# A change to a kernel

A Trainium2 kernel in Tile for eight cores. Each change is traced through the code before it is run; then its result is given, and at the end why.

## The inputs

From the reference program:

~~~python
kernel_name = 'mk_flamingo_gated_d1_seqx_r4_cf25af'
~~~

The reference program's inputs, by name, type and shape, before any split over the cores:

~~~text
x: bfloat16 [16, 512, 256]
ctx_512: bfloat16 [16, 1601, 128]
g_xattn: bfloat16 [1]
g_ffn: bfloat16 [1]
L0_xattn_Wk: bfloat16 [256, 256]
L0_xattn_bk: bfloat16 [256]
L0_xattn_Wq: bfloat16 [256, 256]
L0_xattn_bq: bfloat16 [256]
L0_xattn_Wv: bfloat16 [256, 256]
L0_xattn_bv: bfloat16 [256]
L0_xattn_Wck: bfloat16 [128, 256]
L0_xattn_bck: bfloat16 [256]
L0_xattn_Wcq: bfloat16 [256, 256]
L0_xattn_bcq: bfloat16 [256]
L0_xattn_Wcv: bfloat16 [128, 256]
L0_xattn_bcv: bfloat16 [256]
L0_xattn_Wp: bfloat16 [256, 256]
L0_xattn_bp: bfloat16 [256]
L0_ffn_Wg: bfloat16 [256, 32]
L0_ffn_W1: bfloat16 [32, 256, 128]
L0_ffn_W2: bfloat16 [32, 128, 256]
L0_ffn_W3: bfloat16 [32, 256, 128]
L0_ffn_Ws1: bfloat16 [256, 256]
L0_ffn_Ws2: bfloat16 [256, 256]
L0_ffn_Ws3: bfloat16 [256, 256]
~~~

## The kernel

This version passes the check below.

~~~python
import concourse.bass as bass
import concourse.tile as tile
from concourse import mybir
from concourse.masks import make_identity
from concourse.kernels.custom_comms.mesh import tile_mesh_alltoall_device
F32 = mybir.dt.float32
BF = mybir.dt.bfloat16
I32 = mybir.dt.int32
AF = mybir.ActivationFunctionType
OP = mybir.AluOpType
AX = mybir.AxisListType
PSUM = bass.MemoryType.PSUM
DRAM = bass.MemoryType.DRAM
ET = mybir.EngineType
T, D, NKC, CC, H, E, HID = 512, 256, 1601, 128, 16, 32, 128
NKT = 13
REM = NKC - 12 * 128
TINY = 2.0**-43
BLOCKS = [(0, 0, 256), (0, 256, 256), (1, 0, 256), (1, 256, 128), (1, 384, 128)]
GROUPS = [list(range(8))]
def input_shard_spec():
    return {}
class Unit:
    def __init__(self, gen, now):
        self.gen, self.done = gen, False
        self.now = now
        self.step(now)
    def step(self, now):
        try:
            self.cost, d = next(self.gen)
            self.ready = now + d
        except StopIteration:
            self.done = True
def kernel(tc, ins, outs):
    nc = tc.nc
    V, S, G, PE = nc.vector, nc.scalar, nc.gpsimd, nc.tensor
    out = outs[0]
    pid = nc.partition_id()
    with (
        tc.tile_pool(name="const", bufs=1) as cp,
        tc.tile_pool(name="work", bufs=2) as wk,
        tc.tile_pool(name="probs", bufs=6) as pp,
        tc.tile_pool(name="dram", bufs=5, space=DRAM) as dp,
        tc.tile_pool(name="psS", bufs=3, space=PSUM) as psS,
        tc.tile_pool(name="psA", bufs=1, space=PSUM) as psA,
        tc.tile_pool(name="psM", bufs=1, space=PSUM) as psM,
        tc.manual_schedule(engines={ET.PE, ET.Activation}),
    ):
        wide = [True, 0]
        def misc(dt=F32):
            if wide[0]:
                wide[1] += 1
                if wide[1] % 4:
                    t = psS.tile([128, 1024] if dt == F32 else [128, 2048], dt, name="S", tag="S")
                    return t[:, 0 : 512 if dt == F32 else 1024]
            return psM.tile([128, 512] if dt == F32 else [128, 1024], dt, name="m", tag="m")[:]
        xt, cx = [], []
        for b in range(2):
            t = cp.tile([128, 4, D], BF, name=f"x{b}")
            xt.append(t)
            c = cp.tile([128, NKT, CC], BF, name=f"ctx{b}")
            V.memset(c[:, 12, :], 0.0)
            cx.append(c)
        def load_batch(b):
            src = ins["x"][bass.ds(pid * 2 + b, 1)].rearrange("o (t p) d -> p (o t) d", p=128)
            nc.sync.dma_start(out=xt[b][:], in_=src)
            cs = ins["ctx_512"][bass.ds(pid * 2 + b, 1)]
            nc.sync.dma_start(out=cx[b][:, 0:12, :], in_=cs[:, 0:1536, :].rearrange("o (t p) d -> p (o t) d", p=128))
            nc.sync.dma_start(out=cx[b][0:REM, 12, :], in_=cs[:, 1536:NKC, :].rearrange("o p d -> p (o d)"))
        wraw = {}
        def load_w(nm, q):
            w = ins["L0_xattn_" + nm]
            t = cp.tile([128, w.shape[0] // 128, D], BF, name=nm + "r")
            q.dma_start(out=t[:], in_=w.rearrange("(p c) f -> p c f", p=128))
            wraw[nm] = t
        for nm in ("Wq", "Wk", "Wv"):
            load_w(nm, S)
        load_batch(0)
        for nm in ("Wcq", "Wck", "Wcv"):
            load_w(nm, S)
        brow = cp.tile([6, D], BF, name="brow")
        for i, nm in enumerate(("bq", "bk", "bcq", "bck", "bv", "bcv")):
            S.dma_start(out=brow[i : i + 1, :], in_=ins["L0_xattn_" + nm].rearrange("(o f) -> o f", o=1))
        wp = cp.tile([128, 2, D], BF, name="wp")
        nc.sync.dma_start(out=wp[:], in_=ins["L0_xattn_Wp"].rearrange("(c p) f -> p c f", p=128))
        V.tensor_scalar(wp[:], wp[:], TINY, None, op0=OP.mult)
        bpb = cp.tile([128, D], BF, name="bpb")
        nc.sync.dma_start(out=bpb[:], in_=ins["L0_xattn_bp"].rearrange("(o f) -> o f", o=1).broadcast_to([128, D]))
        gx = cp.tile([128, 2], BF, name="gx")
        nc.sync.dma_start(out=gx[:, 0:1], in_=ins["g_xattn"].rearrange("(o f) -> o f", o=1).broadcast_to([128, 1]))
        nc.sync.dma_start(out=gx[:, 1:2], in_=ins["g_ffn"].rearrange("(o f) -> o f", o=1).broadcast_to([128, 1]))
        wg = cp.tile([128, 2, E], BF, name="wg")
        nc.sync.dma_start(out=wg[:], in_=ins["L0_ffn_Wg"].rearrange("(p c) e -> p c e", p=128))
        load_batch(1)
        w1 = cp.tile([128, E + 2, 2, HID], BF, name="w1")
        w3 = cp.tile([128, E + 2, 2, HID], BF, name="w3")
        w2 = cp.tile([128, E + 2, D], BF, name="w2")
        for s in range(2):
            nc.sync.dma_start(out=w1[:, E + s], in_=ins["L0_ffn_Ws1"][:, s * 128 : s * 128 + 128].rearrange("(p c) h -> p c h", p=128))
            nc.sync.dma_start(out=w3[:, E + s], in_=ins["L0_ffn_Ws3"][:, s * 128 : s * 128 + 128].rearrange("(p c) h -> p c h", p=128))
            nc.sync.dma_start(out=w2[:, E + s], in_=ins["L0_ffn_Ws2"][s * 128 : s * 128 + 128, :])
        for e0 in range(0, E, 8):
            nc.sync.dma_start(out=w1[:, e0 : e0 + 8].rearrange("p e c h -> p e (c h)"), in_=ins["L0_ffn_W1"][e0 : e0 + 8].rearrange("e (p c) h -> p e (c h)", p=128))
            nc.sync.dma_start(out=w3[:, e0 : e0 + 8].rearrange("p e c h -> p e (c h)"), in_=ins["L0_ffn_W3"][e0 : e0 + 8].rearrange("e (p c) h -> p e (c h)", p=128))
            nc.sync.dma_start(out=w2[:, e0 : e0 + 8], in_=ins["L0_ffn_W2"][e0 : e0 + 8].rearrange("e h d -> h e d"))
        ident = cp.tile([128, 128], BF, name="ident")
        make_identity(nc, ident[:])
        tri = cp.tile([128, 2, 128], BF, name="tri")
        G.memset(tri[:], 1.0)
        G.affine_select(out=tri[:], in_=tri[:], pattern=[[0, 2], [1, 128]], compare_op=OP.is_ge, fill=0.0, base=0, channel_multiplier=-1)
        tg = cp.tile([128, 2], F32, name="tg")
        S.activation(tg[:], gx[:], AF.Tanh)
        bpg = cp.tile([128, D], F32, name="bpg")
        G.tensor_scalar(bpg[:], bpb[:], tg[:, 0:1], None, op0=OP.mult)
        bias = cp.tile([128, 2, 6], F32, name="bias")
        for g in range(2):
            mt = misc(BF)
            PE.transpose(mt[:, 0:6], brow[:, g * 128 : (g + 1) * 128], ident[0:6, 0:6])
            V.tensor_copy(bias[:, g, :], mt[:, 0:6])
        bvs = cp.tile([128, 2], F32, name="bvs")
        V.tensor_tensor(bvs[:], bias[:, :, 4], bias[:, :, 5], op=OP.add)
        V.tensor_scalar(bvs[:], bvs[:], 1.0 / TINY, None, op0=OP.mult)
        half = cp.tile([128, 2], F32, name="half")
        hr = cp.tile([128, 4, 2, 16], BF, name="hr")
        G.memset(hr[:], 0.0)
        G.memset(hr[:, :, 0, :], 1.0)
        mt = misc(BF)
        PE.transpose(mt[:, 0:128], hr[:].rearrange("p j s d -> p (j s d)"), ident[:])
        V.tensor_copy(half[:, 0:1], mt[:, 0:1])
        V.tensor_scalar(half[:, 1:2], half[:, 0:1], -1.0, 1.0, op0=OP.mult, op1=OP.add)
        def rsqrt(var, n, nm):
            v = wk.tile([128, n], F32, name="rsv" + nm)
            V.tensor_scalar(v[:], var, 1e-5, None, op0=OP.add)
            ti = wk.tile([128, n], I32, name="rsi" + nm)
            V.tensor_scalar(ti[:], v[:].bitcast(I32), 1, None, op0=OP.logical_shift_right)
            y = wk.tile([128, n], F32, name="rsy" + nm)
            V.tensor_scalar(y[:].bitcast(I32), ti[:], -1.0, float(0x5F3759DF), op0=OP.mult, op1=OP.add)
            a = wk.tile([128, n], F32, name="rsa" + nm)
            for _ in range(4):
                V.tensor_tensor(a[:], y[:], y[:], op=OP.mult)
                V.tensor_tensor(a[:], a[:], v[:], op=OP.mult)
                V.tensor_scalar(a[:], a[:], -0.5, 1.5, op0=OP.mult, op1=OP.add)
                V.tensor_tensor(y[:], y[:], a[:], op=OP.mult)
            return y
        def layernorm(src, n, nm):
            mv = wk.tile([128, n, 2], F32, name="mv" + nm)
            for t in range(n):
                st = wk.tile([128, 6], F32, name="st" + nm)
                V.bn_stats(st[:], src(t))
                V.bn_aggr(mv[:, t, :], st[:])
            r = rsqrt(mv[:, :, 1], n, nm)
            xn = wk.tile([128, n, D], BF, name="xn" + nm, bufs=1)
            for t in range(n):
                V.tensor_scalar(xn[:, t, :], src(t), mv[:, t, 0:1], r[:, t : t + 1], op0=OP.subtract, op1=OP.mult)
            return xn
        kT, kcT, vS, vC, qT, qcT = {}, {}, {}, {}, {}, {}
        done = set()
        def project(b):
            xn = layernorm(lambda t: xt[b][:, t, :], 4, "a")
            xT = wk.tile([128, 2, T], BF, name="xT", bufs=1)
            kT[b] = cp.tile([128, 2, T], BF, name=f"kT{b}")
            qT[b] = cp.tile([128, 4, T], BF, name=f"qT{b}")
            qcT[b] = cp.tile([128, 4, T], BF, name=f"qcT{b}")
            kcT[b] = cp.tile([128, 2, NKT * 128], BF, name=f"kcT{b}")
            vS[b] = cp.tile([128, 4, H, 17], BF, name=f"vS{b}")
            vC[b] = cp.tile([128, NKT, H, 17], BF, name=f"vC{b}")
            G.memset(vS[b][:, :, :, 16:17], TINY)
            G.memset(vC[b][:, 0:12, :, 16:17], TINY)
            G.memset(vC[b][:, 12, :, 16:17], 0.0)
            G.memset(vC[b][0:REM, 12, :, 16:17], TINY)
            yield 560, 6000
            mt = misc(BF)
            mv_ = mt.rearrange("p (c t) -> p c t", c=2)
            for t in range(4):
                for c in range(2):
                    PE.transpose(mv_[:, c, t * 128 : (t + 1) * 128], xn[:, t, :].rearrange("p (d c) -> p c d", c=2)[:, c, :], ident[:])
            V.tensor_copy(xT[:], mv_)
            yield 540, 1200
            def proj(nm, g):
                mt = misc()
                for c in range(2):
                    PE.matmul(mt, wraw[nm][:, c, g * 128 : (g + 1) * 128], xT[:, c, :], start=(c == 0), stop=(c == 1))
                return mt
            def qp(dst, nm, bi, g):
                mt = proj(nm, g)
                for s_ in range(2):
                    V.tensor_scalar(dst[:, 2 * g + s_, :], mt, bias[:, g, bi : bi + 1], half[:, s_ : s_ + 1], op0=OP.add, op1=OP.mult)
                done.add((nm, b, g))
            def kp(g):
                mt = proj("Wk", g)
                V.tensor_scalar(kT[b][:, g, :], mt, bias[:, g, 1:2], None, op0=OP.add)
                done.add(("Wk", b, g))
            ctxT = wk.tile([128, NKT * 128], BF, name="ctxT", bufs=1)
            def cT(k0):
                n = min(4, NKT - k0)
                mt = misc(BF)
                for k in range(n):
                    PE.transpose(mt[:, k * 128 : (k + 1) * 128], cx[b][:, k0 + k, :], ident[:])
                V.tensor_copy(ctxT[:, k0 * 128 : (k0 + n) * 128], mt[:, 0 : n * 128])
            def kc(g, k0):
                n = min(4, NKT - k0)
                mt = misc()
                PE.matmul(mt[:, 0 : n * 128], wraw["Wck"][:, 0, g * 128 : (g + 1) * 128], ctxT[:, k0 * 128 : (k0 + n) * 128], start=True, stop=True)
                V.tensor_scalar(kcT[b][:, g, k0 * 128 : (k0 + n) * 128], mt[:, 0 : n * 128], bias[:, g, 3:4], None, op0=OP.add)
                for k in range(k0, k0 + n):
                    done.add(("Wck", b, g, k))
            def vc(k0):
                n = min(2, NKT - k0)
                mt = misc()
                for k in range(n):
                    PE.matmul(mt[:, k * 256 : k * 256 + 256], ctxT[:, (k0 + k) * 128 : (k0 + k + 1) * 128], wraw["Wcv"][:, 0, :], start=True, stop=True)
                V.tensor_copy(vC[b][:, k0 : k0 + n, :, 0:16].rearrange("p t h d -> p (t h) d"), mt[:, 0 : n * 256].rearrange("p (th d) -> p th d", d=16))
                for k in range(k0, k0 + n):
                    done.add(("Wcv", b, k))
            qp(qT[b], "Wq", 0, 0)
            yield 540, 1500
            kp(0)
            yield 280, 1000
            cT(0)
            yield 540, 800
            qp(qcT[b], "Wcq", 2, 0)
            yield 280, 1500
            kc(0, 0)
            for t2 in range(2):
                yield 540, 1000
                mt = misc()
                for t in range(2):
                    for c in range(2):
                        PE.matmul(mt[:, t * 256 : t * 256 + 256], xT[:, c, (t2 * 2 + t) * 128 : (t2 * 2 + t + 1) * 128], wraw["Wv"][:, c, :], start=(c == 0), stop=(c == 1))
                V.tensor_copy(vS[b][:, t2 * 2 : t2 * 2 + 2, :, 0:16].rearrange("p t h d -> p (t h) d"), mt.rearrange("p (th d) -> p th d", d=16))
                done.add(("Wv", b, t2 * 2))
                done.add(("Wv", b, t2 * 2 + 1))
            for k0 in range(0, NKT, 4):
                if k0:
                    yield 280, 1000
                    cT(k0)
                    yield 280, 800
                    kc(0, k0)
                for k in range(k0, min(NKT, k0 + 4), 2):
                    yield 280, 1000
                    vc(k)
            yield 540, 1000
            qp(qT[b], "Wq", 0, 1)
            yield 540, 1500
            kp(1)
            yield 540, 1000
            qp(qcT[b], "Wcq", 2, 1)
            for k0 in range(0, NKT, 4):
                yield 280, 1000
                kc(1, k0)
        now = [0.0]
        units = []
        proj_units = {}
        def add_unit(gen):
            u = Unit(gen, now[0])
            units.append(u)
            return u
        def run_units(budget, span):
            end = now[0] + span
            while True:
                for u in units:
                    if not u.done and u.ready <= now[0] and u.cost <= budget:
                        budget -= u.cost
                        u.step(now[0] + 600)
                        break
                else:
                    break
            now[0] = end
            units[:] = [u for u in units if not u.done]
        def need(key):
            u = proj_units[key[1]]
            while key not in done:
                u.step(now[0])
                now[0] += 600
        steps, cur, w = [], [], 0
        for bi, (b, q0, Q) in enumerate(BLOCKS):
            for g in range(4):
                segs = [(0, kt, max(0, kt * 128 - q0)) for kt in range((q0 + Q) // 128)] + [(1, kt, 0) for kt in range(NKT)]
                for si, (sc, kt, lo) in enumerate(segs):
                    last = si == len(segs) - 1
                    while lo < Q:
                        n = min(Q - lo, 512 - w)
                        dg = sc == 0 and q0 + lo == kt * 128
                        cur.append((bi, g, sc, kt, lo, n, w, dg, last and lo + n == Q, si == 0 and lo == 0))
                        w += n
                        lo += n
                        if w == 512:
                            steps.append(cur)
                            cur, w = [], 0
        if cur:
            steps.append(cur)
        yqs = {}
        x2s = {}
        def normalise(bi, g, acc):
            b, q0, Q = BLOCKS[bi]
            n = Q // 128
            if g == 0:
                yqs[bi] = wk.tile([128, n, D], BF, name=f"yq{n}")
            rc = wk.tile([128, 2, 2, 4], F32, name="rc")
            V.reciprocal(rc[:, 0:n], acc[:, 0:n, :, :, 16])
            ty = wk.tile([128, 2, 2, 4, 16], F32, name="ty")
            V.tensor_tensor(ty[:, 0:n].rearrange("p a b c d -> p (a b c) d"), acc[:, 0:n, :, :, 0:16].rearrange("p a b c d -> p (a b c) d"), rc[:, 0:n].rearrange("p a b c -> p (a b c)").unsqueeze(2).broadcast_to([128, n * 8, 16]), op=OP.mult)
            for t in range(n):
                dst = yqs[bi][:, t, :].rearrange("p (g r s d) -> p g s r d", g=2, r=4, s=2)[:, g // 2, g % 2]
                V.tensor_tensor(dst, ty[:, t, 0], ty[:, t, 1], op=OP.add)
            if g == 3:
                add_unit(post(bi))
        def emit_S(st):
            sp = [psS.tile([128, 1024], F32, name="S", tag="S")[:].rearrange("p (h q) -> p h q", h=2) for _ in range(2)]
            for bi, g, sc, kt, lo, n, off, dg, last, first in st:
                b, q0, Q = BLOCKS[bi]
                need(("Wq" if sc == 0 else "Wcq", b, g // 2))
                need(("Wk", b, g // 2) if sc == 0 else ("Wck", b, g // 2, kt))
            for bi, g, sc, kt, lo, n, off, dg, last, first in st:
                b, q0, Q = BLOCKS[bi]
                kk, qq = (kT, qT) if sc == 0 else (kcT, qcT)
                for j in range(4):
                    r = 32 * j
                    PE.matmul(sp[j // 2][:, j % 2, off : off + n], kk[b][r : r + 32, g // 2, kt * 128 : (kt + 1) * 128], qq[b][r : r + 32, g, q0 + lo : q0 + lo + n], start=True, stop=True)
            return sp
        def emit_exp(st, sp):
            W = st[-1][6] + st[-1][5]
            Ps = []
            for hp in range(2):
                P = pp.tile([128, 2, 512], BF, name="P")
                Ps.append(P)
                S.activation(P[:, :, 0:W], sp[hp][:, :, 0:W], AF.Exp, scale=0.25)
            for s in st:
                if s[7]:
                    for P in Ps:
                        G.tensor_tensor(P[:, :, s[6] : s[6] + 128], P[:, :, s[6] : s[6] + 128], tri[:], op=OP.mult)
            return Ps
        avq = []
        accs = {}
        def emit_AV():
            while avq:
                (bi, g, sc, kt, lo, n, off, dg, last, first), Ps = avq.pop(0)
                b, q0, Q = BLOCKS[bi]
                need(("Wv" if sc == 0 else "Wcv", b, kt))
                if first:
                    accs[0] = psA.tile([128, 2, 2, 4, 17], F32, name="acc")
                vv = vS if sc == 0 else vC
                for i in range(n // 128):
                    for j in range(4):
                        PE.matmul(accs[0][:, lo // 128 + i, sc, j, :], Ps[j // 2][:, j % 2, off + i * 128 : off + (i + 1) * 128], vv[b][:, kt, 8 * (g // 2) + 2 * j + g % 2, :], start=(first and i == 0 and j == 0), stop=(last and i == n // 128 - 1), skip_group_check=True)
                if last:
                    normalise(bi, g, accs[0])
                    return
        macc = cp.tile([128, E], F32, name="macc")
        G.memset(macc[:], 0.0)
        def post(bi):
            b, q0, Q = BLOCKS[bi]
            n = Q // 128
            yq = yqs[bi]
            xb = wk.tile([128, n, D], F32, name=f"xb{n}")
            for t in range(n):
                G.tensor_tensor(xb[:, t, :], xt[b][:, q0 // 128 + t, :], bpg[:], op=OP.add)
            yield 80 * 2 * n, 1200
            yT = wk.tile([128, 2, Q], BF, name=f"yT{n}")
            mt = misc(BF)
            for t in range(n):
                for c in range(2):
                    PE.transpose(mt[:, c * Q + t * 128 : c * Q + (t + 1) * 128], yq[:, t, c * 128 : (c + 1) * 128], ident[:])
            for c in range(2):
                V.tensor_scalar(yT[:, c, :], mt[:, c * Q : (c + 1) * Q], bvs[:, c : c + 1], None, op0=OP.add)
            yield 280 * n, 1000
            x2 = cp.tile([128, n, D], F32, name=f"x2_{bi}")
            mt = misc()
            for t in range(n):
                for c in range(2):
                    PE.matmul(mt[:, t * D : (t + 1) * D], yT[:, c, t * 128 : (t + 1) * 128], wp[:, c, :], start=(c == 0), stop=(c == 1))
            V.scalar_tensor_tensor(x2[:], mt[:, 0 : n * D].rearrange("p (t d) -> p t d", d=D), tg[:, 0:1], xb[:], op0=OP.mult, op1=OP.add)
            xn = layernorm(lambda t: x2[:, t, :], n, f"f{n}")
            yield 80 * 2 * n, 5500
            xT2 = cp.tile([128, 2, Q], BF, name=f"xT2_{bi}")
            mt = misc(BF)
            for t in range(n):
                for c in range(2):
                    PE.transpose(mt[:, c * Q + t * 128 : c * Q + (t + 1) * 128], xn[:, t, :].rearrange("p (d c) -> p c d", c=2)[:, c, :], ident[:])
            V.tensor_copy(xT2[:], mt[:, 0 : 2 * Q].rearrange("p (c q) -> p c q", c=2))
            yield 60 * n, 900
            mt = misc()
            for t in range(n):
                for c in range(2):
                    PE.matmul(mt[:, t * E : (t + 1) * E], xT2[:, c, t * 128 : (t + 1) * 128], wg[:, c, :], start=(c == 0), stop=(c == 1))
            lg = wk.tile([128, n, E], F32, name=f"lg{n}")
            V.tensor_copy(lg[:], mt[:, 0 : n * E].rearrange("p (t e) -> p t e", e=E))
            mx = wk.tile([128, n, 8], F32, name=f"mx{n}")
            ng = wk.tile([128, n], F32, name=f"ng{n}")
            for t in range(n):
                V.max(mx[:, t, :], lg[:, t, :])
            V.tensor_scalar(ng[:], mx[:, :, 0], -1.0, None, op0=OP.mult)
            yield 0, 1500
            ex = wk.tile([128, n, E], F32, name=f"ex{n}")
            sm = wk.tile([128, n], F32, name=f"sm{n}")
            for t in range(n):
                S.activation(ex[:, t, :], lg[:, t, :], AF.Exp, bias=ng[:, t : t + 1], accum_out=sm[:, t : t + 1])
            wv = wk.tile([128, n, E], BF, name=f"wv{n}")
            rs = wk.tile([128, n], F32, name=f"rs{n}")
            V.reciprocal(rs[:], sm[:])
            for t in range(n):
                V.tensor_copy(mx[:, t, 4:8], mx[:, t, 0:1].broadcast_to([128, 4]))
                rp = wk.tile([128, E], F32, name="rp")
                V.match_replace(rp[:], mx[:, t, :], lg[:, t, :], 3.0e38)
                mk = wk.tile([128, E], F32, name="mk")
                V.tensor_tensor(mk[:], rp[:], lg[:, t, :], op=OP.not_equal)
                G.tensor_tensor(macc[:], macc[:], mk[:], op=OP.add)
                V.scalar_tensor_tensor(wv[:, t, :], ex[:, t, :], rs[:, t : t + 1], mk[:], op0=OP.mult, op1=OP.mult)
            yield 80 * n, 3000
            wT = wk.tile([E, Q], BF, name=f"wT{n}")
            mw = misc(BF)
            for t in range(n):
                PE.transpose(mw[0:E, t * 128 : (t + 1) * 128], wv[:, t, :], ident[:])
            V.tensor_copy(wT[:], mw[0:E, 0:Q])
            wd = dp.tile([E, Q], BF, name=f"wd{bi}", bufs=1)
            nc.sync.dma_start(out=wd[:], in_=wT[:])
            x2s[bi] = (x2, xT2, wd)
        def ffn(bi):
            b, q0, Q = BLOCKS[bi]
            x2, xT2, wd = x2s[bi]
            n = Q // 128
            wbt = wk.tile([128, E * 256], BF, name="wb", bufs=1)
            wb = wbt[:, 0 : E * Q].rearrange("p (e q) -> p e q", e=E)
            nc.sync.dma_start(out=wbt[:, 0 : E * Q], in_=wd[:].rearrange("(o e) q -> o (e q)", o=1).broadcast_to([128, E * Q]))
            y = psA.tile([128, 2, D], F32, name="y", tag="acc")
            order = [E, E + 1] + list(range(E))
            for i, e in enumerate(order):
                h = misc()
                for k, w in enumerate((w1, w3)):
                    for c in range(2):
                        PE.matmul(h[:, k * 256 : k * 256 + Q], w[:, e, c, :], xT2[:, c, :], start=(c == 0), stop=(c == 1))
                th = wk.tile([128, Q], BF, name=f"th{n}", bufs=3)
                S.activation(th[:], h[:, 0:Q], AF.Tanh, scale=0.5)
                u = wk.tile([128, Q], BF, name=f"u{n}", bufs=3)
                V.scalar_tensor_tensor(u[:], th[:], 1.0, h[:, 0:Q], op0=OP.add, op1=OP.mult)
                v = wk.tile([128, Q], BF, name=f"v{n}", bufs=3)
                V.scalar_tensor_tensor(v[:], u[:], 0.5, h[:, 256 : 256 + Q], op0=OP.mult, op1=OP.mult)
                if e < E:
                    gm = wk.tile([128, Q], BF, name=f"g{n}", bufs=3)
                    G.tensor_tensor(gm[:], v[:], wb[:, e, :], op=OP.mult)
                else:
                    gm = v
                for t in range(n):
                    PE.matmul(y[:, t, :], gm[:, t * 128 : (t + 1) * 128], w2[:, e, :], start=(i == 0 and t == 0), stop=(i == E + 1), skip_group_check=True)
            send(bi, y)
        sndt = cp.tile([128, 8 * 256], BF, name="snd")
        G.memset(sndt[:], 0.0)
        def send(bi, y):
            b, q0, Q = BLOCKS[bi]
            x2 = x2s[bi][0]
            n = Q // 128
            snd = sndt[:].rearrange("p (r f) -> p r f", r=8)
            for t in range(n):
                rcvt = wk.tile([128, 8 * 256], BF, name="rcv", bufs=1)
                rcv = rcvt[:].rearrange("p (r f) -> p r f", r=8)
                V.scalar_tensor_tensor(snd[:, 0, :], y[:, t, :], tg[:, 1:2], x2[:, t, :], op0=OP.mult, op1=OP.add)
                tile_mesh_alltoall_device(tc, rcv, snd, replica_groups=GROUPS)
                nc.sync.dma_start(out=out.rearrange("(r b) q d -> b q r d", b=2)[b, q0 + t * 128 : q0 + (t + 1) * 128], in_=rcv)
        proj_units[0] = Unit(project(0), 0.0)
        sp = emit_S(steps[0])
        Ps = emit_exp(steps[0], sp)
        add_unit(proj_units[0].gen and iter(()))
        units.append(proj_units[0])
        wide[0] = False
        for i in range(len(steps)):
            prev = (steps[i], Ps)
            if i + 1 < len(steps):
                if any(BLOCKS[s[0]][0] == 1 for s in steps[i + 1]) and 1 not in proj_units:
                    proj_units[1] = add_unit(project(1))
                sp = emit_S(steps[i + 1])
            emit_AV()
            avq += [(s, Ps) for s in steps[i]]
            if proj_units[0].done and 1 not in proj_units:
                proj_units[1] = add_unit(project(1))
            run_units(800, 1808)
            if i + 1 < len(steps):
                Ps = emit_exp(steps[i + 1], sp)
        while avq:
            emit_AV()
        wide[0] = True
        while units:
            u = units[0]
            if u.done:
                units.pop(0)
            else:
                u.step(now[0])
        for bi in range(len(BLOCKS)):
            ffn(bi)
~~~

## The check

Each version is built for the chip and then run in the instruction-level simulator with its race detector on. The run must end, and the outputs must be finite and agree with the reference within bounds. A version can fail by a data race, a semaphore race, a deadlock, NaN or inf, wrong values, a read of memory that it has not written, or a refusal by the build. The simulator fills memory that was never written with NaN and refuses most reads of bytes that still belong to an earlier tile. Tile gives a tile its slot at its first write; tiles of one tag take their slots in the order in which the code first writes them, while other ready work may be reordered; a deadlock over slots is found when the kernel is built.

## Change 1, to the kernel above

~~~diff
--- before.py
+++ after.py
@@ -44,7 +44,7 @@
         tc.tile_pool(name="psS", bufs=3, space=PSUM) as psS,
         tc.tile_pool(name="psA", bufs=1, space=PSUM) as psA,
         tc.tile_pool(name="psM", bufs=1, space=PSUM) as psM,
-        tc.manual_schedule(engines={ET.PE, ET.Activation}),
+        tc.manual_schedule(engines={ET.PE, ET.Activation, ET.DVE}),
     ):
         wide = [True, 0]
         def misc(dt=F32):
@@ -63,9 +63,11 @@
             cx.append(c)
         def load_batch(b):
             src = ins["x"][bass.ds(pid * 2 + b, 1)].rearrange("o (t p) d -> p (o t) d", p=128)
-            nc.sync.dma_start(out=xt[b][:], in_=src)
+            nc.sync.dma_start(out=xt[b][:, 0:2], in_=src[:, 0:2])
+            nc.sync.dma_start(out=xt[b][:, 2:4], in_=src[:, 2:4])
             cs = ins["ctx_512"][bass.ds(pid * 2 + b, 1)]
-            nc.sync.dma_start(out=cx[b][:, 0:12, :], in_=cs[:, 0:1536, :].rearrange("o (t p) d -> p (o t) d", p=128))
+            for k0, k1 in ((0, 4), (4, 12)):
+                nc.sync.dma_start(out=cx[b][:, k0:k1, :], in_=cs[:, k0 * 128 : k1 * 128, :].rearrange("o (t p) d -> p (o t) d", p=128))
             nc.sync.dma_start(out=cx[b][0:REM, 12, :], in_=cs[:, 1536:NKC, :].rearrange("o p d -> p (o d)"))
         wraw = {}
         def load_w(nm, q):
@@ -73,14 +75,15 @@
             t = cp.tile([128, w.shape[0] // 128, D], BF, name=nm + "r")
             q.dma_start(out=t[:], in_=w.rearrange("(p c) f -> p c f", p=128))
             wraw[nm] = t
-        for nm in ("Wq", "Wk", "Wv"):
+        warm = cp.tile([128, 1], F32, name="warm")
+        V.memset(warm[:], 0.0)
+        S.activation(warm[:], warm[:], AF.Exp)
+        for nm in ("Wq", "Wk", "Wcq", "Wck", "Wv", "Wcv"):
             load_w(nm, S)
         load_batch(0)
-        for nm in ("Wcq", "Wck", "Wcv"):
-            load_w(nm, S)
         brow = cp.tile([6, D], BF, name="brow")
         for i, nm in enumerate(("bq", "bk", "bcq", "bck", "bv", "bcv")):
-            S.dma_start(out=brow[i : i + 1, :], in_=ins["L0_xattn_" + nm].rearrange("(o f) -> o f", o=1))
+            nc.sync.dma_start(out=brow[i : i + 1, :], in_=ins["L0_xattn_" + nm].rearrange("(o f) -> o f", o=1))
         wp = cp.tile([128, 2, D], BF, name="wp")
         nc.sync.dma_start(out=wp[:], in_=ins["L0_xattn_Wp"].rearrange("(c p) f -> p c f", p=128))
         V.tensor_scalar(wp[:], wp[:], TINY, None, op0=OP.mult)
@@ -111,7 +114,6 @@
         tg = cp.tile([128, 2], F32, name="tg")
         S.activation(tg[:], gx[:], AF.Tanh)
         bpg = cp.tile([128, D], F32, name="bpg")
-        G.tensor_scalar(bpg[:], bpb[:], tg[:, 0:1], None, op0=OP.mult)
         bias = cp.tile([128, 2, 6], F32, name="bias")
         for g in range(2):
             mt = misc(BF)
@@ -128,35 +130,30 @@
         PE.transpose(mt[:, 0:128], hr[:].rearrange("p j s d -> p (j s d)"), ident[:])
         V.tensor_copy(half[:, 0:1], mt[:, 0:1])
         V.tensor_scalar(half[:, 1:2], half[:, 0:1], -1.0, 1.0, op0=OP.mult, op1=OP.add)
-        def rsqrt(var, n, nm):
-            v = wk.tile([128, n], F32, name="rsv" + nm)
-            V.tensor_scalar(v[:], var, 1e-5, None, op0=OP.add)
-            ti = wk.tile([128, n], I32, name="rsi" + nm)
-            V.tensor_scalar(ti[:], v[:].bitcast(I32), 1, None, op0=OP.logical_shift_right)
-            y = wk.tile([128, n], F32, name="rsy" + nm)
-            V.tensor_scalar(y[:].bitcast(I32), ti[:], -1.0, float(0x5F3759DF), op0=OP.mult, op1=OP.add)
-            a = wk.tile([128, n], F32, name="rsa" + nm)
-            for _ in range(4):
-                V.tensor_tensor(a[:], y[:], y[:], op=OP.mult)
-                V.tensor_tensor(a[:], a[:], v[:], op=OP.mult)
-                V.tensor_scalar(a[:], a[:], -0.5, 1.5, op0=OP.mult, op1=OP.add)
-                V.tensor_tensor(y[:], y[:], a[:], op=OP.mult)
-            return y
-        def layernorm(src, n, nm):
-            mv = wk.tile([128, n, 2], F32, name="mv" + nm)
-            for t in range(n):
-                st = wk.tile([128, 6], F32, name="st" + nm)
-                V.bn_stats(st[:], src(t))
-                V.bn_aggr(mv[:, t, :], st[:])
-            r = rsqrt(mv[:, :, 1], n, nm)
-            xn = wk.tile([128, n, D], BF, name="xn" + nm, bufs=1)
-            for t in range(n):
-                V.tensor_scalar(xn[:, t, :], src(t), mv[:, t, 0:1], r[:, t : t + 1], op0=OP.subtract, op1=OP.mult)
-            return xn
+        def ln_stats(src, mv, t):
+            st = wk.tile([128, 6], F32, name="st", bufs=4)
+            V.bn_stats(st[:], src)
+            V.bn_aggr(mv[:, t, :], st[:])
+        def rsqrt_start(mv, n):
+            v = wk.tile([128, 4], F32, name="rsv")
+            V.tensor_scalar(v[:, 0:n], mv[:, 0:n, 1], 1e-5, None, op0=OP.add)
+            y = wk.tile([128, 4], F32, name="rsy")
+            V.tensor_scalar(y[:, 0:n].bitcast(I32), v[:, 0:n].bitcast(I32), 1, None, op0=OP.logical_shift_right)
+            V.tensor_scalar(y[:, 0:n].bitcast(I32), y[:, 0:n].bitcast(I32), -1.0, float(0x5F3759DF), op0=OP.mult, op1=OP.add)
+            return v, y
+        def rsqrt_newton(v, y, n, times=1):
+            a = wk.tile([128, 4], F32, name="rsa")
+            for _ in range(times):
+                V.tensor_tensor(a[:, 0:n], y[:, 0:n], y[:, 0:n], op=OP.mult)
+                V.scalar_tensor_tensor(a[:, 0:n], a[:, 0:n], -0.5, v[:, 0:n], op0=OP.mult, op1=OP.mult)
+                V.scalar_tensor_tensor(y[:, 0:n], a[:, 0:n], 1.5, y[:, 0:n], op0=OP.add, op1=OP.mult)
+        def ln_apply(dst, src, mv, y, t):
+            V.tensor_scalar(dst, src, mv[:, t, 0:1], y[:, t : t + 1], op0=OP.subtract, op1=OP.mult)
         kT, kcT, vS, vC, qT, qcT = {}, {}, {}, {}, {}, {}
         done = set()
         def project(b):
-            xn = layernorm(lambda t: xt[b][:, t, :], 4, "a")
+            mv = cp.tile([128, 4, 2], F32, name=f"mv{b}")
+            xn = wk.tile([128, 4, D], BF, name="xna", bufs=1)
             xT = wk.tile([128, 2, T], BF, name="xT", bufs=1)
             kT[b] = cp.tile([128, 2, T], BF, name=f"kT{b}")
             qT[b] = cp.tile([128, 4, T], BF, name=f"qT{b}")
@@ -168,28 +165,35 @@
             G.memset(vC[b][:, 0:12, :, 16:17], TINY)
             G.memset(vC[b][:, 12, :, 16:17], 0.0)
             G.memset(vC[b][0:REM, 12, :, 16:17], TINY)
-            yield 560, 6000
-            mt = misc(BF)
-            mv_ = mt.rearrange("p (c t) -> p c t", c=2)
-            for t in range(4):
-                for c in range(2):
-                    PE.transpose(mv_[:, c, t * 128 : (t + 1) * 128], xn[:, t, :].rearrange("p (d c) -> p c d", c=2)[:, c, :], ident[:])
-            V.tensor_copy(xT[:], mv_)
-            yield 540, 1200
-            def proj(nm, g):
+            def evac(on_act, dst, src, bi):
+                if on_act:
+                    S.activation(dst, src, AF.Identity, bias=bi)
+                else:
+                    V.tensor_scalar(dst, src, bi, None, op0=OP.add)
+            def proj(nm, g, lo, hi):
                 mt = misc()
                 for c in range(2):
-                    PE.matmul(mt, wraw[nm][:, c, g * 128 : (g + 1) * 128], xT[:, c, :], start=(c == 0), stop=(c == 1))
-                return mt
-            def qp(dst, nm, bi, g):
-                mt = proj(nm, g)
+                    PE.matmul(mt[:, 0 : hi - lo], wraw[nm][:, c, g * 128 : (g + 1) * 128], xT[:, c, lo:hi], start=(c == 0), stop=(c == 1))
+                return mt[:, 0 : hi - lo]
+            def qp(dst, nm, bi, g, lo=0, hi=T):
+                mt = proj(nm, g, lo, hi)
                 for s_ in range(2):
-                    V.tensor_scalar(dst[:, 2 * g + s_, :], mt, bias[:, g, bi : bi + 1], half[:, s_ : s_ + 1], op0=OP.add, op1=OP.mult)
-                done.add((nm, b, g))
-            def kp(g):
-                mt = proj("Wk", g)
-                V.tensor_scalar(kT[b][:, g, :], mt, bias[:, g, 1:2], None, op0=OP.add)
-                done.add(("Wk", b, g))
+                    V.tensor_scalar(dst[:, 2 * g + s_, lo:hi], mt, bias[:, g, bi : bi + 1], half[:, s_ : s_ + 1], op0=OP.add, op1=OP.mult)
+                for t in range(lo, hi, 256):
+                    done.add((nm, b, g, t // 256))
+            def kp(g, lo=0, hi=T, on_act=False):
+                mt = proj("Wk", g, lo, hi)
+                evac(on_act, kT[b][:, g, lo:hi], mt, bias[:, g, 1:2])
+                for t in range(lo, hi, 256):
+                    done.add(("Wk", b, g, t // 256))
+            def vproj(t2):
+                mt = misc()
+                for t in range(2):
+                    for c in range(2):
+                        PE.matmul(mt[:, t * 256 : t * 256 + 256], xT[:, c, (t2 * 2 + t) * 128 : (t2 * 2 + t + 1) * 128], wraw["Wv"][:, c, :], start=(c == 0), stop=(c == 1))
+                V.tensor_copy(vS[b][:, t2 * 2 : t2 * 2 + 2, :, 0:16].rearrange("p t h d -> p (t h) d"), mt.rearrange("p (th d) -> p th d", d=16))
+                done.add(("Wv", b, t2 * 2))
+                done.add(("Wv", b, t2 * 2 + 1))
             ctxT = wk.tile([128, NKT * 128], BF, name="ctxT", bufs=1)
             def cT(k0):
                 n = min(4, NKT - k0)
@@ -212,41 +216,67 @@
                 V.tensor_copy(vC[b][:, k0 : k0 + n, :, 0:16].rearrange("p t h d -> p (t h) d"), mt[:, 0 : n * 256].rearrange("p (th d) -> p th d", d=16))
                 for k in range(k0, k0 + n):
                     done.add(("Wcv", b, k))
-            qp(qT[b], "Wq", 0, 0)
-            yield 540, 1500
-            kp(0)
-            yield 280, 1000
-            cT(0)
-            yield 540, 800
-            qp(qcT[b], "Wcq", 2, 0)
-            yield 280, 1500
-            kc(0, 0)
-            for t2 in range(2):
-                yield 540, 1000
-                mt = misc()
-                for t in range(2):
-                    for c in range(2):
-                        PE.matmul(mt[:, t * 256 : t * 256 + 256], xT[:, c, (t2 * 2 + t) * 128 : (t2 * 2 + t + 1) * 128], wraw["Wv"][:, c, :], start=(c == 0), stop=(c == 1))
-                V.tensor_copy(vS[b][:, t2 * 2 : t2 * 2 + 2, :, 0:16].rearrange("p t h d -> p (t h) d"), mt.rearrange("p (th d) -> p th d", d=16))
-                done.add(("Wv", b, t2 * 2))
-                done.add(("Wv", b, t2 * 2 + 1))
-            for k0 in range(0, NKT, 4):
-                if k0:
-                    yield 280, 1000
+            def ctxpart():
+                for k0 in range(0, NKT, 4):
                     cT(k0)
                     yield 280, 800
                     kc(0, k0)
-                for k in range(k0, min(NKT, k0 + 4), 2):
+                    for k in range(k0, min(NKT, k0 + 4), 2):
+                        yield 280, 1000
+                        vc(k)
                     yield 280, 1000
-                    vc(k)
-            yield 540, 1000
+            for h in range(2):
+                tt = (2 * h, 2 * h + 1)
+                for t in tt:
+                    ln_stats(xt[b][:, t, :], mv, t)
+                yield 0, 900
+                mvh = mv[:, 2 * h : 2 * h + 2]
+                v_, y_ = rsqrt_start(mvh, 2)
+                rsqrt_newton(v_, y_, 2, 3)
+                yield 0, 900
+                for t in tt:
+                    ln_apply(xn[:, t, :], xt[b][:, t, :], mvh, y_, t - 2 * h)
+                yield 280, 1200
+                mt = misc(BF)
+                mv_ = mt[:, 0:512].rearrange("p (c t) -> p c t", c=2)
+                for t in tt:
+                    for c in range(2):
+                        PE.transpose(mv_[:, c, (t - 2 * h) * 128 : (t - 2 * h + 1) * 128], xn[:, t, :].rearrange("p (d c) -> p c d", c=2)[:, c, :], ident[:])
+                V.tensor_copy(xT[:, :, 256 * h : 256 * h + 256], mv_)
+                yield 280, 1200
+                if b == 0:
+                    kp(0, 256 * h, 256 * h + 256, h == 0)
+                    yield 280, 1200
+                    qp(qT[b], "Wq", 0, 0, 256 * h, 256 * h + 256)
+                    yield 540, 1200
+                    vproj(h)
+                    yield 540, 1200
+                if b == 0 and h == 0:
+                    qp(qcT[b], "Wcq", 2, 0, 0, 256)
+                    yield 280, 1200
+                    yield from ctxpart()
+            if b == 1:
+                kp(0)
+                yield 540, 1200
+                qp(qT[b], "Wq", 0, 0)
+                yield 540, 1200
+                vproj(0)
+                yield 540, 1200
+                vproj(1)
+                yield 540, 1200
+                qp(qcT[b], "Wcq", 2, 0)
+                yield 280, 1200
+                yield from ctxpart()
+            else:
+                qp(qcT[b], "Wcq", 2, 0, 256, 512)
+                yield 540, 1200
+            kp(1)
+            yield 540, 1200
             qp(qT[b], "Wq", 0, 1)
-            yield 540, 1500
-            kp(1)
-            yield 540, 1000
+            yield 540, 1200
             qp(qcT[b], "Wcq", 2, 1)
             for k0 in range(0, NKT, 4):
-                yield 280, 1000
+                yield 280, 1200
                 kc(1, k0)
         now = [0.0]
         units = []
@@ -309,8 +339,8 @@
             sp = [psS.tile([128, 1024], F32, name="S", tag="S")[:].rearrange("p (h q) -> p h q", h=2) for _ in range(2)]
             for bi, g, sc, kt, lo, n, off, dg, last, first in st:
                 b, q0, Q = BLOCKS[bi]
-                need(("Wq" if sc == 0 else "Wcq", b, g // 2))
-                need(("Wk", b, g // 2) if sc == 0 else ("Wck", b, g // 2, kt))
+                need(("Wq" if sc == 0 else "Wcq", b, g // 2, (q0 + lo) // 256))
+                need(("Wk", b, g // 2, kt // 2) if sc == 0 else ("Wck", b, g // 2, kt))
             for bi, g, sc, kt, lo, n, off, dg, last, first in st:
                 b, q0, Q = BLOCKS[bi]
                 kk, qq = (kT, qT) if sc == 0 else (kcT, qcT)
@@ -370,8 +400,19 @@
                 for c in range(2):
                     PE.matmul(mt[:, t * D : (t + 1) * D], yT[:, c, t * 128 : (t + 1) * 128], wp[:, c, :], start=(c == 0), stop=(c == 1))
             V.scalar_tensor_tensor(x2[:], mt[:, 0 : n * D].rearrange("p (t d) -> p t d", d=D), tg[:, 0:1], xb[:], op0=OP.mult, op1=OP.add)
-            xn = layernorm(lambda t: x2[:, t, :], n, f"f{n}")
-            yield 80 * 2 * n, 5500
+            yield 0, 1000
+            mv = wk.tile([128, 2, 2], F32, name="mvf")
+            xn = wk.tile([128, n, D], BF, name=f"xnf{n}", bufs=1)
+            for t in range(n):
+                ln_stats(x2[:, t, :], mv, t)
+            yield 0, 800
+            v_, y_ = rsqrt_start(mv, n)
+            rsqrt_newton(v_, y_, n, 1)
+            yield 0, 800
+            rsqrt_newton(v_, y_, n, 2)
+            for t in range(n):
+                ln_apply(xn[:, t, :], x2[:, t, :], mv, y_, t)
+            yield 80 * 2 * n, 900
             xT2 = cp.tile([128, 2, Q], BF, name=f"xT2_{bi}")
             mt = misc(BF)
             for t in range(n):
@@ -398,6 +439,7 @@
             wv = wk.tile([128, n, E], BF, name=f"wv{n}")
             rs = wk.tile([128, n], F32, name=f"rs{n}")
             V.reciprocal(rs[:], sm[:])
+            yield 0, 600
             for t in range(n):
                 V.tensor_copy(mx[:, t, 4:8], mx[:, t, 0:1].broadcast_to([128, 4]))
                 rp = wk.tile([128, E], F32, name="rp")
@@ -457,9 +499,11 @@
                 tile_mesh_alltoall_device(tc, rcv, snd, replica_groups=GROUPS)
                 nc.sync.dma_start(out=out.rearrange("(r b) q d -> b q r d", b=2)[b, q0 + t * 128 : q0 + (t + 1) * 128], in_=rcv)
         proj_units[0] = Unit(project(0), 0.0)
+        need(("Wq", 0, 0, 0))
         sp = emit_S(steps[0])
         Ps = emit_exp(steps[0], sp)
-        add_unit(proj_units[0].gen and iter(()))
+        S.activation(tg[:], gx[:], AF.Tanh)
+        G.tensor_scalar(bpg[:], bpb[:], tg[:, 0:1], None, op0=OP.mult)
         units.append(proj_units[0])
         wide[0] = False
         for i in range(len(steps)):
@@ -472,7 +516,8 @@
             avq += [(s, Ps) for s in steps[i]]
             if proj_units[0].done and 1 not in proj_units:
                 proj_units[1] = add_unit(project(1))
-            run_units(800, 1808)
+            run_units(400, 904)
+            run_units(400, 904)
             if i + 1 < len(steps):
                 Ps = emit_exp(steps[i + 1], sp)
         while avq:
~~~

### Trace

1. Hunks in order.
- `manual_schedule` gains `ET.DVE`: vector instructions keep code order.
- `load_batch`: x split 0:2 and 2:4; ctx split into tiles 0:4 and 4:12.
- `warm` tile, memset, Exp; weight loads reordered; `brow` rows move to the sync queue.
- `bpg` multiply leaves its place; the early Tanh stays.
- `rsqrt` and `layernorm` become `ln_stats`, `rsqrt_start`, `rsqrt_newton`, `ln_apply` with tags `st` (4 slots), `rsv`, `rsy`, `rsa` (2 slots each).
- `project`: half-wise layernorm, transposes and projections; `evac` may use ScalarE; `done` keys gain a 256-column index; `ctxpart` generator.
- `emit_S` asks for the longer keys.
- `post`: layernorm split by yields; an extra `yield 0, 600`.
- Start-up: an explicit `need`, a second Tanh, the `bpg` multiply, one `add_unit` removed.
- Main loop: `run_units(800, 1808)` becomes two `run_units(400, 904)`.

2. Loads. `src` is [128, 4, 256]; halves 0:2 and 2:4 cover four tiles. Context pieces 0:512 and 512:1536 rows land in tiles 0..3 and 4..11; tile 12 keeps its own load over the memset. Every byte is still written before use.

3. `warm` is written by `V.memset` before Exp reads and rewrites it in place. `brow` has six rows from six DMAs on another queue, and the transpose of `brow[:, ...]` depends on all of them. Nothing is left unwritten.

4. `bpg`: first read is `G.tensor_tensor(xb[:, t, :], ..., bpg[:], ...)` in `post`, which is only created after `normalise` at g == 3, inside the main loop. The multiply now stands before that loop, after a Tanh that rewrites `tg` with the same values. The writer precedes the reader.

5. Layernorm arithmetic. The old step was y·(1.5 − 0.5·v·y²). The new one makes a = y², then a = (a·−0.5)·v, then y = (a+1.5)·y: identical. `rsqrt_start` shifts the bits of v right, then multiplies by −1 and adds 0x5F3759DF, as before, now in place. Three passes instead of four leave an error far below bf16 resolution. For h = 1, `mvh = mv[:, 2:4]`, and `t - 2 * h` is 0 and 1, so indices agree with `ln_stats` at t = 2, 3.

6. Can a `need` loop spin because a key is never added? Query keys use `(q0 + lo) // 256`: 0 for block 0 and block 2, 1 for blocks 1, 3, 4 (256 and 384 both give 1). `qp` and `kp` add `t // 256` for t in range(lo, hi, 256), so whole-T calls add 0 and 1, half calls one each. `Wcq` group 0 of batch 0 gets index 0 in the h == 0 branch and 1 in the `else` branch. `Wk` with `kt // 2` is 0 or 1. All keys get added.

7. Does batch 1 overwrite the single-slot `xT`, `xna`, `ctxT` while batch 0 still needs them? `kc(1, 12)` is the last action of `project(0)`, and the key ("Wck", 0, 1, 12) is required in block 0 at g = 2. The same `u.step` that emits it raises StopIteration, so `done` is set long before batch 1 begins. Those slots hand over in code order.

8. The main loop budget. `run_units` takes a unit only if `u.cost <= budget`, with `self.cost, d = next(self.gen)` giving the cost of the coming step. The budget starts at 400 on each call and is not carried over. Which yields exceed 400? In `project`, every 540; in `post`, `yield 280 * n, 1000`, which is 560 for n = 2. The diff leaves that line untouched. Is there another way to step such a unit?

9. For `project` there is: `need` steps `proj_units` with no budget, so it only runs late. For `post`, `need` never reaches it. The only other place is the final `while units:` drain, after all of `steps`. So a `post` with n = 2 stops at `yield 280 * n` until the drain. With the old budget of 800, 560 fitted.

10. What does a stopped `post` hold? Its first step wrote `xb` (tag `xb2`, pool `wk`, 2 slots). Its second, cost 80·2·2 = 320, fits in 400 and wrote `yT` (tag `yT2`, 2 slots). Still to come are the PE matmuls reading `yT[:, c, ...]` and `V.scalar_tensor_tensor(x2[:], ..., xb[:], ...)`. `yq2` is already finished with, since its transposes are in the second step.

11. Count of n = 2 blocks: BLOCKS 0, 1, 2 have Q = 256.
- End of block 0: post(0) takes slot one of `xb2` and `yT2`, then stops.
- End of block 1: post(1) takes slot two of each, then stops.
- End of block 2: post(2) is created; its Unit constructor emits the `xb` writes, a third tile of `xb2`. After 1200 more units of time, in block 3's loop, its 320-cost step is taken by `run_units`, emitting transposes and `V.tensor_scalar(yT[:, c, :], ...)`, a third tile of `yT2`.

12. Can the third `yT2` tile get a slot? It needs all readers of post(0)'s `yT` finished. Those are PE matmuls emitted only in the drain. PE and DVE are both in the `manual_schedule` set, so each keeps code order. DVE sits at the `yT` write; everything later on DVE waits, including `normalise` of blocks 3 and 4. PE before the drain must start block 4's `acc` in `psA` with bufs=1, whose slot is freed by block 3's `normalise`, behind the blocked DVE write. PE therefore never arrives at post(0)'s matmuls. The cycle is closed: DVE yT write → PE drain matmul → PE accumulator start → DVE normalise → DVE yT write.

13. Could free reordering escape it? Only GpSimd and the sync queue's DMAs may be reordered, and none of the edges in step 12 is theirs. The third `xb2` write on GpSimd waits as well, on a DVE read in the drain. Even if DVE were free, the single `m` slot of `psM` holds post(2)'s transposes until that `yT` write, so the next PE use of `m` also stops.

14. Remaining places. `rsy` with 2 slots is held over a zero-cost yield in `post`; n = 2 posts do not even reach it before the drain, where units run one after another. `S.activation(dst, src, AF.Identity, bias=bi)` reads PSUM and writes SBUF with a [128,1] bias, which ScalarE permits. `mt[:, 0:512]` as 2 × 256 bf16 fits the bank.

15. Weighing. Data paths, keys, indices and operands close. The halved budget strands 560-cost steps, so three `post` units compete for two slots of `yT2` and `xb2`, on every schedule since PE and DVE orders are fixed. The forecast is a slot deadlock, expected to be found when the kernel is built.

Verdict before the run: it deadlocks (chance of passing: 4 in 100).

### Result

The version deadlocked.

~~~text
concourse.bass_interp.DeadlockException: Deadlock detected!
Tile xb2_3738 (needed by I-3739, InstTensorTensor from kernel.py::387) is waiting for a slot of tag 'xb2' (without tag= or offset=, a tile's tag is its name) of pool 'work' (bufs=2); all of that tag's slots are held by xb2_1508, xb2_2669.
Tile yT2_3780 (needed by I-3786, InstTensorScalarPtr from kernel.py::395) is waiting for a slot of tag 'yT2' (without tag= or offset=, a tile's tag is its name) of pool 'work' (bufs=2); all of that tag's slots are held by yT2_1550, yT2_2720.
Tile acc_3932 (needed by I-3933, InstMatmult from kernel.py::375) is waiting for a slot of tag 'acc' (without tag= or offset=, a tile's tag is its name) of pool 'psA' (bufs=1); all of that tag's slots are held by acc_3763.
If the tiles on a line above must be live at the same time, raise bufs= for their tag or give some of them another tag.
Core 0, ins I-3787, InstTensorScalarPtr from kernel.py::395 deadlocked waiting for instruction I-3786, InstTensorScalarPtr from kernel.py::395 to start in instruction I-3787
Core 0, ins I-3906, InstReciprocal from kernel.py::330 deadlocked waiting for instruction I-3787, InstTensorScalarPtr from kernel.py::395 to start in instruction I-3906
Core 0, ins I-3908, InstTensorTensor from kernel.py::332 deadlocked waiting for instruction I-3906, InstReciprocal from kernel.py::330 to complete in instruction I-3908
Core 0, ins I-3909, InstTensorTensor from kernel.py::335 deadlocked waiting for instruction I-3908, InstTensorTensor from kernel.py::332 to complete in instruction I-3909
Core 0, ins I-3934, InstMatmult from kernel.py::375 deadlocked waiting for instruction I-3933, InstMatmult from kernel.py::375 to start in instruction I-3934
Core 0, ins I-3935, InstMatmult from kernel.py::375 deadlocked waiting for instruction I-3934, InstMatmult from kernel.py::375 to start in instruction I-3935
Core 0, ins I-3936, InstMatmult from kernel.py::375 deadlocked waiting for in
~~~

## Trying a fix

Steps 8 to 12 found this fault: `xb2_3738` and `yT2_3780` are the third tiles of two-slot tags, and `acc_3932` waits behind them. The patch lets each `run_units` call admit the largest cost, 560; raising both calls to that also frees the 540-cost steps of `project`.

~~~diff
--- before.py
+++ after.py
@@ -517,6 +517,6 @@
             if proj_units[0].done and 1 not in proj_units:
                 proj_units[1] = add_unit(project(1))
-            run_units(400, 904)
-            run_units(400, 904)
+            run_units(560, 904)
+            run_units(560, 904)
             if i + 1 < len(steps):
                 Ps = emit_exp(steps[i + 1], sp)
~~~

Every yielded cost is now at most the budget, so `post` of block 0 should end long before block 2 does and return its `xb2` and `yT2` slots. The new risk is overlap: `project(1)` and a `post` share the two slots of `rsv` and `rsy`, but two holders fit. No `m` tile lives across a yield. The collective part, not reached before, could still hide a second fault, though its code is unchanged. Chance of passing: 85 in 100.

The patched version passed the check.

The pass confirms that admitting 560-cost steps in both calls removes the deadlock; the patched version was not run on a chip. The patch cures the fault and keeps the two shorter calls, but gives up the total of 800 per iteration: up to 1120 may now be spent. The admission of the 540-cost steps in `project` was not tested alone. Dividing the step behind `yield 280 * n, 1000` in `post` might have served as well; it was not tried.

## Why change 1 failed

A unit waiting in `run_units` can advance only if one call's budget covers the whole cost of its next step, because `u.cost <= budget` is tested afresh and nothing carries over. A `post` unit that no call can admit keeps its slots until the final drain, since `need` steps only the `project` units, and with PE and DVE both in `manual_schedule` no later reader can move forward to free them. The passing kernel had the same yield in `post`, but `run_units(800, 1808)` admitted it.

On a chip. The build stops while the instructions are being ordered, so no program exists and nothing reaches a chip.

The trace in hindsight. Steps 8 to 12 decided it, and the message confirms the blocked slots. Step 7's "long before batch 1 begins" does not hold for `project(1)`, which the loop creates in the first iteration that finds batch 0's unit done; the order it relies on still holds. Step 12 takes the accumulator of block 4, which PE does have to start, but a new `acc` is made for every block and head group. The cycle therefore closes sooner: by the numbering, `acc_3763` comes just after `xb2_3738`, so `acc_3932` is likely block 3's second group. The other closures (keys, `bpg`, layernorm) match the code; the patched version, which keeps those lines, passed. No second fault showed.

To carry over. When a per-call budget that gates work units is split into smaller calls without carry-over, compare every unit's single-step cost with the new cap. Then count the slots held by units that cannot step until a later drain.
